# A change to a kernel

A Trainium2 kernel in raw Bass. Each change is traced through the code before it is run; then its result is given, and at the end why.

## The inputs

From the reference program:

~~~python
kernel_name = 'mk_prb_d2_jaxref_r8_f9c1cd'
~~~

The reference program's inputs, by name, type and shape:

~~~text
L0_attn_x: float32 [32, 256, 128]
L0_attn_Wq: float32 [128, 128]
L0_attn_bq: float32 [128]
L0_attn_Wdown: float32 [128, 32]
L0_attn_bdown: float32 [32]
L0_attn_Wup: float32 [32, 256]
L0_attn_bup: float32 [256]
L0_attn_Wout: float32 [128, 128]
L0_attn_bout: float32 [128]
L0_ffn_W_gate: float32 [128, 8]
L0_ffn_W_in: float32 [8, 128, 512]
L0_ffn_b_in: float32 [8, 512]
L0_ffn_W_out: float32 [8, 512, 128]
L0_ffn_b_out: float32 [8, 128]
L1_attn_W_in: float32 [128, 384]
L1_attn_b_in: float32 [384]
L1_attn_k0: float32 [1, 128, 128]
L1_attn_k1: float32 [1, 128, 128]
L1_attn_gamma: float32 [128]
L1_attn_beta: float32 [128]
L1_attn_W_out: float32 [128, 128]
L1_attn_b_out: float32 [128]
L1_ffn_gate_w: float32 [8, 128]
L1_ffn_w1: float32 [8, 128, 512]
L1_ffn_b1: float32 [8, 512]
L1_ffn_w2: float32 [8, 512, 128]
L1_ffn_b2: float32 [8, 128]
~~~

## The kernel

This version passes the check below. Parts that the changes do not touch are left out, as marked.

~~~python
import concourse.bass as bass
from concourse import mybir
from contextlib import ExitStack
P = 128
BATCH, TIME, D = 32, 256, 128
BLKS = TIME // P
NT = BATCH * BLKS
H, DH = 16, 8
LAT = 32
E, HID = 8, 512
MK = HID // P
FT = 256
FR = FT // P
NF = 2 * NT * P // FT + E - 1
NFL = NF
DR = D + 2
FILL = 8
NFILL = -(-NF * FT // (FILL * P))
TOKS = NT * P
TAPS = 128
SCALE = float(DH) ** -0.5
EPS = 1e-5
BIG = 3.0e38
C_ID, C_TRI, C_R8, C_THR, C_IOTA = 0, P, 2 * P, 2 * P + E, 2 * P + E + NT * P // FT
C_END = C_IOTA + NFL + 2
NTHR = NT * P // FT
W_Q, W_G0, W_O0, W_IN1, W_G1, W_O1, W_GAM, W_BET, W_END = 0, 128, 136, 264, 648, 656, 784, 785, 786
R_END = 1024
B_QKV, B_O0, B_IN1, B_O1, B_END = 0, 3 * D, 4 * D, 7 * D, 8 * D
WCAT = HID + MK * D + MK
NPAIR = NT // 2
NG = NT // 4
OWN = 11
T_FIRST = 10
QKV_APART = T_FIRST + 2
def tiles_of(b):
    f0, f1 = (7 * (b - T_FIRST + i) // 2 for i in range(2))
    return [f for f in range(max(f0, 0), min(f1, NF))]
FIRST = tuple((j, j + 16) for j in range(0, NT, 16))
ROWS_EARLY, ROWS_ACT = 3, 11
COUNTS_AT = 7
LAST_STEP = max(NPAIR + 2, T_FIRST + 2 * NF // 7)
def mixed_layers(nc, x, consts, w128, w32, rows, moe0, bout0, moe1, bout1, kpad0, kpad1, out):
    fp32, bf16, i32, u32 = mybir.dt.float32, mybir.dt.bfloat16, mybir.dt.int32, mybir.dt.uint32
    ALU, ACT, AX = mybir.AluOpType, mybir.ActivationFunctionType, mybir.AxisListType
    ds = bass.ds
    ctx = ExitStack()
    with ctx:
        def sb(name, shape, dt=fp32):
            return ctx.enter_context(nc.sbuf_tensor(name, shape, dt))
        def sem(name):
            return ctx.enter_context(nc.semaphore(name))
        def dram(name, shape, dt=fp32):
            return nc.dram_tensor(name, shape, dt, kind="Internal").ap()
# ... lines 55 to 60 left out
        X = sb("X", [P, NT, D])
        XN = sb("XN", [P, NT, DR])
        BG = sb("BG", [P, 16384])
        FF = sb("FF", [P, 8736])
        TPB = sb("TPB", [P, 3072 + FILL * DR])
# ... lines 66 to 90 left out
        tags = sb("tags", [P, 2, NT], u32)
        ident = cst[:, C_ID:C_ID + P]
        tri = cst[:, C_TRI:C_TRI + P]
        rank8 = cst[:, C_R8:C_R8 + E]
        thr = cst[:, C_THR:C_THR + NTHR]
        iota = cst[:, C_IOTA:C_IOTA + NFL]
        prod = BG[:, 0:8192].rearrange("p (s n) -> p s n", s=2)
        prodv = BG[:, 8192:12288]
        xp = BG[:, 12288:13312].rearrange("p (s n) -> p s n", s=4)
        S = BG[:, 13312:14336].rearrange("p (s n) -> p s n", s=2)
# ... lines 101 to 103 left out
        O = BG[:, 14432:14688]
        On = BG[:, 14688:15456].rearrange("p (s n) -> p s n", s=3)
        OT = BG[:, 15456:15712]
        Y0 = BG[:, 0:8192].rearrange("p (s c n) -> p s c n", s=4, c=8)
# ... lines 108 to 117 left out
        V = BG[:, 0:8192]
        X1 = BG[:, 8192:16384]
        R = X1.rearrange("p (j d) -> p j d", d=D)
# ... lines 121 to 130 left out
        HT = FF[:, 0:8192].rearrange("p (g n) -> p g n", g=NG)
        rws = TPB[0:1, 0:R_END]
        qkv = TPB[:, 0:3072].rearrange("p (s t n) -> p s t n", s=4, t=2)
        pat = TPB[:, 3072:3072 + FILL * DR]
        rts = [[a[:, i * 512:(i + 1) * 512].rearrange("p (j e) -> p j e", e=E) for i in range(7)] for a in (FF, TPB)]
# ... lines 136 to 138 left out
        ps = [ctx.enter_context(nc.psum_tensor(f"ps{i}", [P, 512], fp32)) for i in range(8)]
        psH = ps[0:4]
        psT, psY, psQ, psA = ps[4:8]
        psC = [psQ, psA]
        psS = [psH[2], psH[3]]
        psO = [psH[2], psH[3], psQ, psA]
        psV = [psT, psY, psH[0], psH[1]]
        psP = psA
        s_x = [sem(f"x_loaded{i}") for i in range(4)]
        s_cst = sem("weights_loaded")
# ... lines 149 to 163 left out
        s_zf = [sem(f"sorted_x{n}_filled") for n in range(2)]
        s_v = sem("vector_step")
        s_bf = sem("bout_loaded")
        s_bo3st = sem("bout_parts_stored")
# ... lines 168 to 180 left out
        s_route = sem("routed")
        s_sc = sem("rows_scattered")
        s_w = [sem(f"expert_tile_loaded{i}") for i in range(4)]
        s_xs = [sem(f"rows_loaded{i}") for i in range(4)]
        s_XT = sem("rows_transposed")
        s_xsT = sem("xsT_ready")
        s_H = sem("hidden_psum")
        s_gelu = sem("hidden_ready")
        s_Y = sem("expert_out_psum")
        s_yev = sem("expert_out_ready")
        s_ysc = [sem(f"expert_out_scattered{i}") for i in range(4)]
        s_yl = [sem(f"token_outputs_loaded{i}") for i in range(4)]
        s_xp = [sem(f"xp_loaded{i}") for i in range(4)]
        s_qps = sem("qkv_psum")
        s_qkv = sem("qkv_ready")
        s_pp = sem("pool_product_halves")
        s_own = sem("vector_products_ready")
        s_S = sem("scores_psum")
        s_sub = sem("scores_ready")
        s_exp = sem("probs_ready")
        s_pv = sem("values_weighted")
        s_on = sem("heads_ready")
        s_ot = sem("heads_transposed")
        s_otsb = sem("headsT_ready")
        s_ao = sem("attention_out_psum")
        s_xup = sem("attention_added")
        s_comb = sem("combined")
        s_resst = sem("x1_stored")
        s_resld = sem("x1_loaded")
        s_hg = sem("hn_ready")
        s_xnr = sem("layer1_rows_ready")
        s_rev = sem("reversed_times_ready")
        s_pps = sem("projection_psum")
        s_pev = sem("projection_ready")
        s_gps = sem("second_gate_psum")
        s_gev = sem("second_gate_ready")
        s_tp = [sem(f"toeplitz_loaded{i}") for i in range(3)]
# ... lines 218 to 232 left out
        YW = 8 * 2 * D
        def qkv_bank(m, t):
            return (psT, psY)[t] if m < QKV_APART else psQ
        def wait(eng, s, n):
            if n > 0:
                eng.wait_ge(s, n)
        def qk_product(eng, b, t, h0=0, n=H):
            q = qkv[:, b % 4, t, h0 * DH:(h0 + n) * DH].rearrange("p (h e) -> p h e", h=n)
            k = qkv[:, b % 4, t, D:2 * D].rearrange("p (g e) -> p g e", g=H)
            o = t * 2048 + h0 * D
            return eng.tensor_tensor(
                prod[:, b % 2, o:o + n * D].rearrange("p (h g e) -> p h g e", h=n, g=H),
                q[:, :, None, :].to_broadcast([P, n, H, DH]), k[:, None, :, :].to_broadcast([P, n, H, DH]), ALU.mult)
        @block.sync
        def _(sp):
# ... lines 248 to 251 left out
            def fill(layer, c):
                sp.dma_start(fill_v[layer][c, :, :], pat).then_inc(s_zf[layer], 16)
            def load_xp(m):
                wait(sp, s_qps, 2 * (m - 4) + 2)
                sp.dma_start(xp[:, m % 4, :], xt_pairs[m // 2, m % 2, :, :]).then_inc(s_xp[m % 4], 16)
# ... lines 257 to 270 left out
            def load_rows(layer, f):
                G = layer * NF + f
                sp.dma_start(xs[:, G % 4, :, :].rearrange("p r n -> p (r n)"), sx_v[layer][f, :, :])\
                    .then_inc(s_xs[G % 4], 16)
            def load_weights(layer, f):
                G = layer * NF + f
                e = sp.value_load(eid[0:1, f:f + 1], min_val=0, max_val=E - 1)
                sp.dma_start(wc[:, G % 4, :], moe[layer][ds(e, 1), :, :].rearrange("a p n -> p (a n)"))\
                    .then_inc(s_w[G % 4], 16)
                sp.dma_start(bo[0:3, G % 4, :], bo3_d[layer][:, ds(e * D, D)]).then_inc(s_w[G % 4], 16)
            def first_tiles(layer):
                sp.wait_ge(s_route, layer + 1)
                for f in range(4):
                    load_weights(layer, f)
                sp.wait_ge(s_sc, 16 * 2 * NT * (layer + 1))
                for f in range(4):
                    load_rows(layer, f)
            def tile_ahead(layer, f):
                sp.wait_ge(s_yev, layer * NF + f - 3)
                load_rows(layer, f)
                load_weights(layer, f)
            def store_out(i):
                sp.wait_ge(s_oev, 2 * i + 2)
                sp.wait_ge(s_comb, 8 + i + 1)
                k, b0 = i // 4, (i % 4) * 8
                sp.dma_start(out_v[:, k, b0:b0 + 8, :], R[:, 8 * i:8 * i + 8, :]).then_inc(s_out, 16)
            def load_outputs(layer):
# ... lines 298 to 300 left out
                for i in range(8):
                    if layer == 0 and i == 0:
                        sp.wait_ge(s_sub, NPAIR)
                    if layer == 1 and i == 0:
                        sp.wait_ge(s_cg, NG)
                    wait(sp, s_comb, 8 * layer + i - 3 if i >= 4 else 0)
                    sp.dma_start(Yr[layer][:, i % 4, :, :].rearrange("p c n -> p (c n)"),
                                 y_v[layer][:, i * YW:(i + 1) * YW]).then_inc(s_yl[i % 4], 16)
# ... lines 309 to 326 left out
            def conv_matrices(cv):
                for n in range(D // 8):
                    N = 16 * cv + n
                    wait(sp, s_cmm, N - 2)
                    if N == 2:
                        sp.wait_ge(s_gps, NG)
                    src = bass.AP(kpad[cv].tensor, n * (8 * 3 * TAPS) + cv, [[1, P], [3 * TAPS, 8], [1, 2 * P]])
                    sp.dma_start(tp[N % 3], src).then_inc(s_tp[N % 3], 16)
# ... lines 335 to 354 left out
        def _(pool):
            psteps = [0]
            def plink(ins):
                psteps[0] += 1
                ins.then_inc(s_pst, 1)
                pool.wait_ge(s_pst, psteps[0])
            plink(pool.memset(pat, 0.0))
            pool.iota(patr[:, :, D].bitcast(u32), [[1, FILL]], base=2 * TOKS, channel_multiplier=FILL).then_inc(s_pat, 1)
            for k in range(2):
                pool.iota(tags[:, k, :], [[2, NT]], base=k, channel_multiplier=2 * NT)
            def split(dst, src, left):
                plink(pool.tensor_copy(dst[:, 0, :], src))
                plink(pool.tensor_tensor(left, src, dst[:, 0, :], ALU.subtract))
                plink(pool.tensor_copy(dst[:, 1, :], left))
                plink(pool.tensor_tensor(left, left, dst[:, 1, :], ALU.subtract))
                plink(pool.tensor_copy(dst[:, 2, :], left))
# ... lines 371 to 390 left out
            def beside_tensor_engine(layer, n):
                if layer == 0:
                    if n >= 14 and n % 6 == 2:
                        b, half = divmod((n - 14) // 6, 2)
                        if half:
                            wait(pool, s_pv, b)
                        else:
                            pool.wait_ge(s_own, b + 2)
                elif n < 34:
                    if n >= 6 and n % 4 == 2:
# ... lines 401 to 403 left out
            def scatter(layer):
# ... lines 405 to 408 left out
                for k in range(2):
# ... lines 410 to 412 left out
                    for j in range(NT):
                        beside_tensor_engine(layer, k * NT + j)
                        pool.indirect_dma_start(
                            sorted_x[layer], bass.IndirectOffsetOnAxis(ap=idx[:, k, j:j + 1], axis=0),
                            XN[:, j, :], None).then_inc(s_sc, 16)
            def scatter_outputs(layer, f):
                G = layer * NF + f
                pool.wait_ge(s_yev, G + 1)
                for r in range(FR):
                    pool.indirect_dma_start(
                        y_d[layer], bass.IndirectOffsetOnAxis(ap=yidx[:, G % 4, r:r + 1], axis=0),
                        ys[:, G % 4, r * D:(r + 1) * D], None).then_inc(s_ysc[G % 4], 16)
            scatter(0)
            for b in range(OWN - 1, LAST_STEP + 1):
# ... lines 427 to 440 left out
        def _(act):
# ... lines 442 to 448 left out
            def copy_xT(layer, g):
                G = layer * NG + g
                act.wait_ge(s_tr, G + 1)
                if layer == 0:
                    wait(act, s_gate, G - 7)
                    wait(act, s_xtst[g % 8], 16 * (g // 8))
                    act.copy(xT0[:, g % 8, :], psH[g % 2][:, :]).then_inc(s_xt, 1)
                else:
                    act.copy(HT[:, g, :], psH[g % 4][:, :]).then_inc(s_xt, 1)
            def std_dev(n, j0, j1, norms):
                act.wait_ge(s_var, n)
                act.activation(sdev[:, 0:norms, j0:j1], var[:, 0:norms, j0:j1], ACT.Sqrt).then_inc(s_rstd, 1)
            def rows_T(layer, f):
                G = layer * NF + f
                act.wait_ge(s_XT, G + 1)
                wait(act, s_H, 2 * (G - 2) + 2)
                act.copy(xsT[:, G % 2, :], psT[:, 0:FT]).then_inc(s_xsT, 1)
            def gelus(layer, f):
                G = layer * NF + f
                wait(act, s_Y, G - 1)
                for m in range(MK):
                    if m % 2 == 0:
                        act.wait_ge(s_H, 2 * G + 1 + m // 2)
                    g = act.activation(hT[:, G % 2, m, :], psH[2 * (G % 2) + m // 2][:, (m % 2) * FT:(m % 2 + 1) * FT],
                                       ACT.Gelu, bias=wc[:, G % 4, HID + MK * D + m:HID + MK * D + m + 1])
                g.then_inc(s_gelu, 1)
            def expert_evac(layer, f):
                G = layer * NF + f
                act.wait_ge(s_Y, G + 1)
                wait(act, s_ysc[G % 4], 32 * (G // 4))
                act.copy(yidx[:, G % 4, :], xs[:, G % 4, :, D].bitcast(u32))
                for r in range(FR):
                    t = act.activation(ys[:, G % 4, r * D:(r + 1) * D], psY[:, r * D:(r + 1) * D], ACT.Copy,
                                       scale=xs[:, G % 4, r, D + 1:D + 2])
                t.then_inc(s_yev, 1)
            def evac_qkv(m, t):
                bank = qkv_bank(m, t)
                act.wait_ge(s_qps, 2 * m + t + 1)
                if t == 0:
                    wait(act, s_pv, m - 3)
                if m < OWN:
                    if t == 0:
                        wait(act, s_own, m - 1)
                    for dst, c in ((psH[m % 2][:, t * D:(t + 1) * D], 0), (qkv[:, m % 4, t, D:2 * D], D)):
                        act.copy(dst.rearrange("p (e h) -> p e h", e=DH),
                                 bank[:, c:c + D].rearrange("p (h e) -> p e h", e=DH))
                    act.copy(qkv[:, m % 4, t, 2 * D:3 * D], bank[:, 2 * D:3 * D]).then_inc(s_qkv, 1)
                else:
                    act.copy(qkv[:, m % 4, t, :], bank[:, 0:3 * D]).then_inc(s_qkv, 1)
            def pair_heads(b):
                act.wait_ge(s_ot, b + 1)
                wait(act, s_ao, b)
                act.copy(OT, psQ[:, 0:256]).then_inc(s_otsb, 1)
            def pair_exp(b):
                act.wait_ge(s_sub, b + 1)
                wait(act, s_pv, b)
                act.activation(psP[:, :], S[:, b % 2, :], ACT.Exp, scale=SCALE).then_inc(s_exp, 1)
            std_dev(1, *FIRST[0], 1)
            std_dev(2, *FIRST[1], 1)
            for g in range(8):
                copy_xT(0, g)
            std_dev(3, *FIRST[2], 1)
            for g in range(8, 12):
                copy_xT(0, g)
            std_dev(4, *FIRST[3], 1)
            for g in range(12, NG):
                copy_xT(0, g)
            act.wait_ge(s_inps, 1)
            win = w1s[:, W_IN1:W_IN1 + 3 * D]
            act.activation(win, win, ACT.Copy, scale=w1s[:, W_GAM:W_GAM + 1]).then_inc(s_gam, 1)
            for m in range(2):
                for t in range(2):
                    evac_qkv(m, t)
            act.wait_ge(s_rin, 1)
            act.activation(best[:, 4, :], best[:, 4, :], ACT.Exp).then_inc(s_ex, 1)
            for b in range(LAST_STEP + 1):
                tiles = tiles_of(b)
                if b == T_FIRST:
                    rows_T(0, 0)
                    rows_T(0, 1)
                for c in range(max(len(tiles), 3)):
                    if c < len(tiles):
                        gelus(0, tiles[c])
                    if c == 0 and 3 <= b < NPAIR + 3:
                        pair_heads(b - 3)
                    if c == 2 and b + 2 < NPAIR:
                        evac_qkv(b + 2, 0)
                    if c == (1 if b < T_FIRST else 2) and b < NPAIR:
                        pair_exp(b)
                    if c < len(tiles) and tiles[c] > 0:
                        expert_evac(0, tiles[c] - 1)
                    if c < len(tiles) and tiles[c] + 2 < NF:
                        rows_T(0, tiles[c] + 2)
                    if c < len(tiles) and tiles[c] == NF - 1:
                        expert_evac(0, NF - 1)
                    if c == 2 and b + 2 < NPAIR:
                        evac_qkv(b + 2, 1)
            def norm_rows(dst, j, n):
                return act.activation(dst, X[:, j, :], ACT.Identity, scale=rstd[:, n, j:j + 1], bias=shift[:, n, j:j + 1])
            for q in range(4):
                std_dev(5 + q, 16 * q, 16 * q + 16, 2)
# ... lines 550 to 553 left out
                for g in range(4 * q, 4 * q + 4):
                    wait(act, s_tr, NG + g - 1 if g >= 2 else 0)
                    for k in range(4):
                        t = norm_rows(xg[:, g % 2, k * D:(k + 1) * D], 4 * g + k, 1)
# ... lines 558 to 564 left out
            def reverse(g):
                act.copy(xT[:, g % 2, :].rearrange("p (k n) -> p k n", k=4),
                         HT[:, g, :].rearrange("p (k n) -> p k n", k=4)[:, :, ::-1]).then_inc(s_rev, 1)
# ... lines 568 to 593 left out
            def out_T(g):
                act.wait_ge(s_ctr, g + 1)
                wait(act, s_ops, g - 1)
                act.copy(xT[:, g % 2, :], psH[g % 2][:, :]).then_inc(s_cT, 1)
            for g in range(NG):
                out_T(g)
        @block.tensor
        def _(pe):
# ... lines 602 to 604 left out
            def key_value(row):
                kv = row.rearrange("p (g e) -> p g e", g=H)
                return ((0, kv[:, :, 0:DH]), (D, kv[:, :, DH:2 * DH].rearrange("p g e -> p e g")))
            for c0, w in key_value(w3s[:, P:P + 2 * D]):
                t = pe.matmul(psT[:, c0:c0 + D], w3s[:, 0:P], w, start=True, stop=True)
# ... lines 610 to 618 left out
            def transposes_and_gates(layer, wg):
# ... lines 620 to 624 left out
                def gates(g):
                    pe.wait_ge(s_xt, NG * layer + g + 1)
                    if layer == 0 and g == 12:
                        pe.wait_ge(s_inf, 1)
                    for k in range(4):
                        j = 4 * g + k
                        bank, c0 = (psQ, j * E) if j < 48 else (psA, (j - 48) * E)
                        n = min(P, 512 - c0)
                        src = xT0[:, g % 8, :] if layer == 0 else HT[:, g, :]
                        t = pe.matmul(bank[:, c0:c0 + n], src[:, k * P:(k + 1) * P],
                                      w1s[:, wg:wg + n], start=True, stop=True)
                    t.then_inc(s_gate, 1)
                for g in range(NG):
                    if layer == 0:
                        bank = psH[g % 2]
                        pe.wait_ge(s_xn, g + 1)
                        wait(pe, s_xt, g - 1)
                    else:
                        bank = psH[g % 4]
                        pe.wait_ge(s_hg, g + 1)
                        wait(pe, s_xt, NG + g - 3 if g >= 4 else 0)
                    for k in range(4):
                        src = XN[:, 4 * g + k, 0:D] if layer == 0 else xg[:, g % 2, k * D:(k + 1) * D]
                        t = pe.transpose(bank[:, k * P:(k + 1) * P], src, ident)
                    t.then_inc(s_tr, 1)
                    if g > 0:
                        gates(g - 1)
                gates(NG - 1)
            def route_counts(layer):
                pe.wait_ge(s_rank, layer + 1)
                pe.matmul(psA[:, 0:E], tri, small[:, 0, :], start=True, stop=True)
                pe.matmul(psA[:, E:2 * E], ones[:, :], small[:, 0, :], start=True, stop=True).then_inc(s_tot, 1)
            def rows_X(layer, f):
                G = layer * NF + f
                pe.wait_ge(s_xs[G % 4], 16 * (G // 4 + 1))
                wait(pe, s_xsT, G)
                for r in range(FR):
                    t = pe.transpose(psT[:, r * P:(r + 1) * P], xs[:, G % 4, r, 0:D], ident)
                t.then_inc(s_XT, 1)
            def hidden(layer, f):
                G = layer * NF + f
                pe.wait_ge(s_w[G % 4], 32 * (G // 4 + 1))
                pe.wait_ge(s_xsT, G + 1)
                wait(pe, s_gelu, G - 1)
                if G < 2:
                    pe.wait_ge((s_own, s_sub)[G], OWN)
                for m in range(MK):
                    t = pe.matmul(psH[2 * (G % 2) + m // 2][:, (m % 2) * FT:(m % 2 + 1) * FT],
                                  wc[:, G % 4, m * P:(m + 1) * P], xsT[:, G % 2, :], start=True, stop=True)
                    if m % 2 == 1:
                        t.then_inc(s_H, 1)
            def expert_out(layer, f):
                G = layer * NF + f
                pe.wait_ge(s_gelu, G + 1)
                wait(pe, s_yev, G)
                pe.matmul(psY[:, 0:FT].rearrange("p (r d) -> p r d", r=FR), ones3[:, :],
                          bo[:, G % 4, None, :].to_broadcast([P, FR, D]), start=True, stop=False)
                for r in range(FR):
                    for m in range(MK):
                        t = pe.matmul(psY[:, r * P:(r + 1) * P], hT[:, G % 2, m, r * P:(r + 1) * P],
                                      wc[:, G % 4, HID + m * D:HID + (m + 1) * D],
                                      start=False, stop=(r == FR - 1 and m == MK - 1))
                t.then_inc(s_Y, 1)
            def heads_T(b):
                pe.wait_ge(s_on, b + 1)
                pe.wait_ge(s_qkv, 2 * min(b + 5, NPAIR))
                wait(pe, s_xup, b)
                for t in range(2):
                    i = pe.transpose(psQ[:, t * P:(t + 1) * P], On[:, b % 3, t * P:(t + 1) * P], ident)
                i.then_inc(s_ot, 1)
            def heads_out(b):
                pe.wait_ge(s_otsb, b + 1)
                pe.matmul(psQ[:, 0:256].rearrange("p (t d) -> p t d", t=2), ones3[:, :],
                          b3[:, None, B_O0:B_O0 + D].to_broadcast([P, 2, D]), start=True, stop=False)
                for t in range(2):
                    i = pe.matmul(psQ[:, t * P:(t + 1) * P], OT[:, t * P:(t + 1) * P],
                                  w1s[:, W_O0:W_O0 + D], start=False, stop=(t == 1))
                i.then_inc(s_ao, 1)
            def sum_products(b):
                pe.wait_ge(s_own, b + 1)
                wait(pe, s_sub, b - 1)
                pr = prod[:, b % 2, :].rearrange("p (t e n) -> p e t n", t=2, e=DH)
                for e in range(DH):
                    t = pe.matmul(psS[b % 2][:, :].rearrange("p (t n) -> p t n", t=2), ident, pr[:, e, :, :],
                                  start=(e == 0), stop=(e == DH - 1))
                t.then_inc(s_S, 1)
            def qkv_tile(m, t):
                bank = qkv_bank(m, t)
                if t == 0:
                    pe.wait_ge(s_xp[m % 4], 16 * (m // 4 + 1))
                if m < QKV_APART:
                    wait(pe, s_qkv, 2 * m - 1 + t)
                else:
                    pe.wait_ge(s_qkv, 2 * m + t)
                    if t == 0:
                        wait(pe, s_xup, m - 4)
                pe.matmul(bank[:, 0:3 * D], ones3[:, :], b3[:, B_QKV:B_QKV + 3 * D], start=True, stop=False)
                pe.matmul(bank[:, 0:3 * D], xp[:, m % 4, t * P:(t + 1) * P], wqkv[:, :], start=False, stop=True)\
                    .then_inc(s_qps, 1)
            transposes_and_gates(0, W_G0)
            pe.wait_ge(s_set, 2)
            pe.wait_ge(s_b3, 32)
            for m in range(2):
                for t in range(2):
                    qkv_tile(m, t)
            route_counts(0)
            sum_products(0)
            pe.wait_ge(s_route, 1)
            for b in range(LAST_STEP + 1):
                tiles = tiles_of(b)
                if b == T_FIRST:
                    pe.wait_ge(s_qkv, 2 * QKV_APART)
                    rows_X(0, 0)
                for c in range(max(len(tiles), 3)):
                    if c == 1 and 3 <= b < NPAIR + 3:
                        heads_out(b - 3)
                    if c == 1 and b + 1 < OWN:
                        sum_products(b + 1)
                    if c < len(tiles) and tiles[c] + 1 < NF:
                        rows_X(0, tiles[c] + 1)
                    if c < len(tiles):
                        hidden(0, tiles[c])
                    if c == 0 and 3 <= b < NPAIR + 3:
                        heads_T(b - 3)
                    if c == 2 and b + 2 < NPAIR:
                        qkv_tile(b + 2, 0)
                    if c < len(tiles) and tiles[c] > 0:
                        expert_out(0, tiles[c] - 1)
                    if c < len(tiles) and tiles[c] == NF - 1:
                        expert_out(0, NF - 1)
                    if c == 2 and b + 2 < NPAIR:
                        qkv_tile(b + 2, 1)
            transposes_and_gates(1, W_G1)
            def project(u):
# ... lines 759 to 761 left out
                pe.matmul(bank[:, :].rearrange("p (j n) -> p j n", j=2), ones3[:, :],
                          b3[:, None, B_IN1:B_IN1 + 2 * D].to_broadcast([P, 2, 2 * D]), start=True, stop=False)
                for k in range(2):
                    c0 = (2 * (u % 2) + k) * P
# ... lines 766 to 770 left out
            def project_gate2(g):
                wait(pe, s_gev, g - 1)
                bank = psH[2 + g % 2]
                pe.matmul(bank[:, :].rearrange("p (k d) -> p k d", k=4), ones3[:, :],
                          b3[:, None, B_IN1 + 2 * D:B_IN1 + 3 * D].to_broadcast([P, 4, D]), start=True, stop=False)
                for k in range(4):
                    t = pe.matmul(bank[:, k * P:(k + 1) * P], HT[:, g, k * P:(k + 1) * P],
                                  w1s[:, W_IN1 + 2 * D:W_IN1 + 3 * D], start=False, stop=(k == 3))
                t.then_inc(s_gps, 1)
# ... lines 780 to 790 left out
            def convolution(cv):
                diag = P if cv == 0 else 0
                for n in range(D // 8):
                    N = 16 * cv + n
                    pe.wait_ge(s_tp[N % 3], 16 * (N // 3 + 1))
                    wait(pe, s_cev, N - 1)
                    for k in range(8):
                        col, bank = 512 * n + 64 * k, psC[n % 2]
                        n0, n1 = (2 * NT, NT + NT // 2) if k < 7 else (NT, NT // 2)
                        c0 = k * NT + NT // 2
                        pe.matmul(bank[:, k * NT:k * NT + n0], tp[N % 3][:, k, diag:diag + P], V[:, col:col + n0],
# ... lines 802 to 817 left out
            def out_tiles_T(g):
                pe.wait_ge(s_cg, g + 1)
                wait(pe, s_cT, g - 1)
                for k in range(4):
                    t = pe.transpose(psH[g % 2][:, k * P:(k + 1) * P], X[:, 4 * g + k, :], ident)
                t.then_inc(s_ctr, 1)
            def out_project(g):
                pe.wait_ge(s_cT, g + 1)
                wait(pe, s_oev, g - 3)
                bank = psO[g % 4]
                pe.matmul(bank[:, :].rearrange("p (k d) -> p k d", k=4), ones3[:, :],
                          b3[:, None, B_O1:B_O1 + D].to_broadcast([P, 4, D]), start=True, stop=False)
                for k in range(4):
                    t = pe.matmul(bank[:, k * P:(k + 1) * P], xT[:, g % 2, k * P:(k + 1) * P],
                                  w1s[:, W_O1:W_O1 + D], start=False, stop=(k == 3))
                t.then_inc(s_ops, 1)
# ... lines 834 to 839 left out
        def _(dve):
            steps = [0]
            def mark(ins):
                steps[0] += 1
                ins.then_inc(s_v, 1)
                return steps[0]
            def link(ins):
                dve.wait_ge(s_v, mark(ins))
            def stats_of(src, j0, j1, loads=False):
                for j in range(j0, j1):
                    if loads and j % 16 == 0:
                        dve.wait_ge(s_x[j // 16], 16)
                    t = dve.bn_stats(stats[:, j, :], src[:, j, :])
                link(t)
            def variance(j0, j1, norms):
                me, qe, mo, qo = (stats[:, j0:j1, i] for i in (1, 2, 4, 5))
                mn, rv, tm = mean[:, j0:j1], rawv[:, j0:j1], tmp[:, 0, j0:j1]
                dve.tensor_tensor(mn, me, mo, ALU.add)
                dve.tensor_tensor(rv, qe, qo, ALU.add)
                link(dve.tensor_tensor(tm, me, mo, ALU.subtract))
                link(dve.scalar_tensor_tensor(out=tm, in0=tm, scalar=0.25, in1=tm, op0=ALU.mult, op1=ALU.mult))
                link(dve.scalar_tensor_tensor(out=rv, in0=rv, scalar=1.0 / D, in1=tm, op0=ALU.mult, op1=ALU.add))
                t = dve.tensor_scalar(var[:, 0, j0:j1], rv, 1.0, EPS, ALU.mult, ALU.add)
                if norms == 2:
                    t = dve.tensor_scalar(var[:, 1, j0:j1], rv, 1.0 + EPS, EPS * EPS, ALU.mult, ALU.add)
                t.then_inc(s_var, 1)
            def inverse_root(n, j0, j1, norms):
                r, v, t, sd = (a[:, 0:norms, j0:j1] for a in (rstd, var, tmp, sdev))
                dve.wait_ge(s_var, n)
                dve.wait_ge(s_rstd, n)
                link(dve.reciprocal(r, sd))
                link(dve.tensor_tensor(t, r, r, ALU.mult))
                link(dve.scalar_tensor_tensor(out=t, in0=t, scalar=-0.5, in1=v, op0=ALU.mult, op1=ALU.mult))
                link(dve.scalar_tensor_tensor(out=r, in0=t, scalar=1.5, in1=r, op0=ALU.add, op1=ALU.mult))
                return dve.scalar_tensor_tensor(
                    out=shift[:, 0:norms, j0:j1], in0=mean[:, None, j0:j1].to_broadcast([P, norms, j1 - j0]), scalar=-0.5,
                    in1=r, op0=ALU.mult, op1=ALU.mult)
            def norm_rows(j):
                return dve.tensor_scalar(XN[:, j, 0:D], X[:, j, :], rstd[:, 0, j:j + 1], shift[:, 0, j:j + 1],
                                         ALU.mult, ALU.add)
            def normalise(j0, j1):
                for j in range(j0, j1):
                    t = norm_rows(j)
                    if j % 4 == 3:
                        t.then_inc(s_xn, 1)
            m1, m2, k1, k2, ta, tb = (best[:, i, :] for i in range(6))
            base, tot, nt, end, off = (small[:, i, :] for i in range(1, 6))
            def bt(ap, n):
                return ap[:, :, None].to_broadcast([P, NT, n])
            def be(ap):
                return ap[:, None, :].to_broadcast([P, NT, E])
            def route_scores(layer):
# ... lines 892 to 894 left out
                if layer == 0:
                    rt_L = rts[0][0]
                    dve.tensor_copy(rt_L[:, 0:48, :], first)
                    link(dve.tensor_copy(rt_L[:, 48:NT, :], rest))
                else:
                    rt_X, ratio = rts[1][6], best[:, 5, :]
                    dve.tensor_tensor(rt_X[:, 0:48, :], first, ratio[:, 0:48, None].to_broadcast([P, 48, E]), ALU.mult)
                    link(dve.tensor_tensor(rt_X[:, 48:NT, :], rest, ratio[:, 48:NT, None].to_broadcast([P, 16, E]),
                                           ALU.mult))
                    link(dve.tensor_reduce(m1, rt_X, AX.X, ALU.max))
                    link(dve.tensor_tensor(rt_X, rt_X, bt(m1, E), ALU.subtract))
                    dve.sem_inc(s_rin, 1)
            def route_softmax():
                rt_L, rt_X = rts[1][0], rts[1][6]
                dve.wait_ge(s_ex, 2)
                link(dve.tensor_reduce(m1, rt_X, AX.X, ALU.add))
                link(dve.reciprocal(m2, m1))
                link(dve.tensor_tensor(rt_L, rt_X, bt(m2, E), ALU.mult))
            def route_best(layer, n):
                rt_L, oh1, oh2, t0 = rts[layer][0:4]
                m, k, oh = ((m1, k1, oh1), (m2, k2, oh2))[n]
                link(dve.tensor_reduce(m, rt_L, AX.X, ALU.max))
                link(dve.tensor_tensor(t0, rt_L, bt(m, E), ALU.is_equal))
                link(dve.tensor_tensor(t0, t0, be(rank8), ALU.mult))
                link(dve.tensor_reduce(k, t0, AX.X, ALU.max))
                link(dve.tensor_tensor(oh, be(rank8), bt(k, E), ALU.is_equal))
                if n == 0:
                    link(dve.scalar_tensor_tensor(out=rt_L, in0=oh, scalar=-BIG, in1=rt_L, op0=ALU.mult, op1=ALU.add))
            def route_weights(layer):
                if layer == 0:
                    dve.wait_ge(s_ex, 1)
                    link(dve.tensor_scalar(tb, ta, 1.0, None, ALU.add))
                    link(dve.reciprocal(wt[:, 0, :], tb))
                    link(dve.tensor_tensor(wt[:, 1, :], ta, wt[:, 0, :], ALU.mult))
                else:
                    link(dve.tensor_tensor(ta, m1, m2, ALU.add))
                    link(dve.tensor_scalar(ta, ta, 1e-9, None, ALU.add))
                    link(dve.reciprocal(tb, ta))
                    dve.tensor_tensor(wt[:, 0, :], m1, tb, ALU.mult)
                    link(dve.tensor_tensor(wt[:, 1, :], m2, tb, ALU.mult))
            def route_ranks(layer):
                _, oh1, oh2, _, Mk, C, _ = rts[layer]
                if layer == 0:
                    link(dve.tensor_tensor(ta, m2, m1, ALU.subtract))
                    dve.sem_inc(s_rin, 1)
                link(dve.tensor_tensor(Mk, oh1, oh2, ALU.add))
                for e in range(E):
                    sc = dve.tensor_tensor_scan(C[:, :, e], ones[:, 0:NT], Mk[:, :, e], 0.0, ALU.mult, ALU.add)
                link(sc)
                dve.tensor_copy(small[:, 0, :], C[:, NT - 1, :]).then_inc(s_rank, 1)
            def route_offsets(layer):
# ... lines 946 to 948 left out
                cmp = rcmp[:, 0:E * NTHR].rearrange("p (e q) -> p e q", e=E)
                link(dve.tensor_tensor(cmp, tot[:, :, None].to_broadcast([P, E, NTHR]),
                                       thr[:, None, :].to_broadcast([P, E, NTHR]), ALU.is_gt))
                link(dve.tensor_reduce(nt, cmp, AX.X, ALU.add))
                link(dve.tensor_tensor_scan(end, ones[:, 0:E], nt, 0.0, ALU.mult, ALU.add))
                link(dve.tensor_tensor(off, end, nt, ALU.subtract))
                link(dve.tensor_scalar(off, off, float(FT), -1.0, ALU.mult, ALU.add))
                link(dve.tensor_tensor(off, off, base, ALU.add))
                link(dve.tensor_tensor(C, C, be(off), ALU.add))
            def route_rows(layer):
                rt_L, oh1, oh2, t0, _, C, _ = rts[layer]
                rcmp = rcmps[layer]
                for k, oh in ((0, oh1), (1, oh2)):
                    link(dve.tensor_tensor(t0, C, oh, ALU.mult))
                    link(dve.tensor_reduce(ta, t0, AX.X, ALU.add))
                    link(dve.tensor_copy(idx[:, k, :], ta))
                dve.sem_inc(s_rows, 1)
                ecmp = rcmp[:, 0:NFL * E].rearrange("p (f e) -> p f e", e=E)
                link(dve.tensor_tensor(ecmp, iota[:, :, None].to_broadcast([P, NFL, E]),
                                       end[:, None, :].to_broadcast([P, NFL, E]), ALU.is_ge))
                ef = rt_L.rearrange("p j e -> p (j e)")[:, 0:NFL]
                link(dve.tensor_reduce(ef, ecmp, AX.X, ALU.add))
                dve.tensor_scalar(eid[:, :], ef, float(E - 1), None, ALU.min).then_inc(s_route, 1)
            def own_product(b):
                dve.wait_ge(s_qkv, 2 * b + 2)
                n = DH // 2
                for t in range(2):
                    for e0 in (0, n):
                        q = psH[b % 2][:, t * D + e0 * H:t * D + (e0 + n) * H].rearrange("p (e h) -> p e h", e=n)
                        k = qkv[:, b % 4, t, D + e0 * H:D + (e0 + n) * H].rearrange("p (e g) -> p e g", e=n)
                        o = t * 2048 + e0 * H * H
                        i = dve.tensor_tensor(
                            prod[:, b % 2, o:o + n * H * H].rearrange("p (e h g) -> p e h g", e=n, h=H),
                            q[:, :, :, None].to_broadcast([P, n, H, H]), k[:, :, None, :].to_broadcast([P, n, H, H]),
                            ALU.mult)
                i.then_inc(s_own, 1)
            def scores(b):
                S3 = S[:, b % 2, :].rearrange("p (n g) -> p n g", g=H)
                if b < OWN:
                    dve.wait_ge(s_S, b + 1)
                    raw = psS[b % 2][:, :].rearrange("p (n g) -> p n g", g=H)
                else:
                    dve.wait_ge(s_pp, 2 * (b - OWN) + 2)
                    link(dve.tensor_reduce(S[:, b % 2, :], prod[:, b % 2, :].rearrange("p (n d) -> p n d", d=DH),
                                           AX.X, ALU.add))
                    raw = S3
                wait(dve, s_sub, b)
                link(dve.tensor_reduce(Mx, raw, AX.X, ALU.max))
                dve.tensor_tensor(S3, raw, Mx[:, :, None].to_broadcast([P, 2 * H, H]), ALU.subtract).then_inc(s_sub, 1)
            def add_heads(b):
                dve.wait_ge(s_ao, b + 1)
                xv = X[:, 2 * b:2 * b + 2, :].rearrange("p a d -> p (a d)")
                dve.tensor_tensor(xv, xv, psQ[:, 0:256], ALU.add).then_inc(s_xup, 1)
            def weighted(b):
                dve.wait_ge(s_exp, b + 1)
                summed = mark(dve.tensor_reduce(Sm, psP[:, :].rearrange("p (n g) -> p n g", g=H), AX.X, ALU.add))
                for t in range(2):
                    v = qkv[:, b % 4, t, 2 * D:3 * D].rearrange("p (e g) -> p e g", e=DH)
                    for h0 in (0, H // 2):
                        n, o, so = H // 2, t * 2048 + h0 * D, t * 256 + h0 * H
                        i = dve.tensor_tensor(
                            prodv[:, o:o + n * D].rearrange("p (h e g) -> p h e g", h=n, e=DH),
                            psP[:, so:so + n * H].rearrange("p (h g) -> p h g", h=n)[:, :, None, :]
                            .to_broadcast([P, n, DH, H]),
                            v[:, None, :, :].to_broadcast([P, n, DH, H]), ALU.mult)
                i.then_inc(s_pv, 1)
                dve.wait_ge(s_v, summed)
                inverted = mark(dve.reciprocal(Rc, Sm))
                if b >= 2:
                    add_heads(b - 2)
                dve.wait_ge(s_pv, b + 1)
                reduced = mark(dve.tensor_reduce(O, prodv.rearrange("p (n g) -> p n g", g=H), AX.X, ALU.add))
                dve.wait_ge(s_v, max(inverted, reduced))
                wait(dve, s_ot, b - 2)
                dve.tensor_tensor(On[:, b % 3, :].rearrange("p (n e) -> p n e", e=DH), O.rearrange("p (n e) -> p n e", e=DH),
                                  Rc[:, :, None].to_broadcast([P, 2 * H, DH]), ALU.mult).then_inc(s_on, 1)
            def combine(layer, dst, i):
                dve.wait_ge(s_yl[i % 4], 16 * (2 * layer + i // 4 + 1))
                y = Yr[layer][:, i % 4, :, :]
                dv = dst[:, 8 * i:8 * i + 8, :]
                link(dve.tensor_tensor(dv, dv, y[:, :, D:2 * D], ALU.add))
                dve.tensor_tensor(dv, dv, y[:, :, 0:D], ALU.add).then_inc(s_comb, 1)
                dve.wait_ge(s_comb, 8 * layer + i + 1)
            dve.memset(ones[:, :], 1.0)
            dve.memset(b3[:, :], 0.0)
            for a in (bo[:, :, :], ones3[:, :]):
                i = dve.memset(a, 0.0)
            link(i)
            dve.memset(ones3[0:3, :], 1.0).then_inc(s_b3set, 1)
            dve.wait_ge(s_w3, 16)
            dve.tensor_copy(bdn[:, :], w3s[:, P + 2 * D:P + 2 * D + 1].to_broadcast([LAT, P])).then_inc(s_set, 1)
            def first_stats(n):
                stats_of(X, *FIRST[n], loads=True)
                variance(*FIRST[n], 1)
            def first_rows(n):
                link(inverse_root(n + 1, *FIRST[n], 1))
                normalise(*FIRST[n])
# ... lines 1046 to 1058 left out
                first_rows(n)
            route_scores(0)
            route_best(0, 0)
            route_best(0, 1)
            route_ranks(0)
            route_weights(0)
            route_offsets(0)
            route_rows(0)
            for s in range(8):
                dve.wait_ge(s_xtst[s], 16 * (NG // 8))
            own_product(0)
            dve.wait_ge(s_bo3st, 32)
            dve.wait_ge(s_b3xst, 16)
            for b in range(NPAIR + 1):
                if b + 1 < OWN:
                    own_product(b + 1)
                if b < NPAIR:
                    scores(b)
                if b >= 1:
                    weighted(b - 1)
            for b in range(NPAIR - 2, NPAIR):
                add_heads(b)
            dve.wait_ge(s_xup, NPAIR)
            for q in range(4):
                for i in (2 * q, 2 * q + 1):
                    combine(0, X, i)
                stats_of(X, 16 * q, 16 * q + 16)
                variance(16 * q, 16 * q + 16, 2)
                inverse_root(5 + q, 16 * q, 16 * q + 16, 2).then_inc(s_shift, 1)
            ratio = best[:, 5, :]
            link(dve.tensor_tensor(ratio, rstd[:, 0, :], rstd[:, 1, :], ALU.mult))
            link(dve.tensor_tensor(ratio, ratio, var[:, 1, :], ALU.mult))
            dve.wait_ge(s_shift, 4)
            for q in range(4):
                for j in range(16 * q + (ROWS_ACT if q < 3 else 0), 16 * q + 16):
                    t = norm_rows(j)
                if q % 2 == 1:
# ... lines 1096 to 1107 left out
            for g in range(NG):
                dve.wait_ge(s_gps, g + 1)
                dve.tensor_copy(X2j[:, 4 * g:4 * g + 4, :], psH[2 + g % 2][:, :].rearrange("p (j n) -> p j n", j=4))\
                    .then_inc(s_gev, 1)
            def conv_gate(cv, n, gate):
                dve.wait_ge(s_cmm, 16 * cv + n + 1)
                sl = slice(512 * n, 512 * n + 512)
                dve.tensor_tensor(V[:, sl], psC[n % 2][:, :], gate[:, sl], ALU.mult).then_inc(s_cev, 1)
            dve.wait_ge(s_pev, NT // 2)
            dve.wait_ge(s_gev, NG)
# ... lines 1118 to 1129 left out
            def block_out(g):
                dve.wait_ge(s_ops, g + 1)
                rv = R[:, 4 * g:4 * g + 4, :].rearrange("p a d -> p (a d)")
                dve.tensor_tensor(rv, rv, psO[g % 4][:, :], ALU.add).then_inc(s_oev, 1)
# ... lines 1134 to 1141 left out
def kernel(**inputs):
# ... lines 1143 to 1147 left out
    consts = _np.concatenate([
        _np.eye(P), _np.triu(_np.ones((P, P)), 1), _np.tile(_np.arange(E, 0, -1), (P, 1)),
        _np.tile(FT * _np.arange(NTHR), (P, 1)), _np.tile(_np.arange(NFL), (P, 1)),
        -1.0 * (_np.arange(P)[:, None] >= [[1, 2]])], 1).astype(_np.float32)
    def experts(w_in, b_in, w_out):
        return _np.concatenate([w_in, w_out.reshape(E, MK, P, D).transpose(0, 2, 1, 3).reshape(E, P, MK * D),
                                b_in.reshape(E, MK, P).transpose(0, 2, 1)], 2)
    def padded(k):
        return _np.pad(k, ((0, 0), (TAPS, TAPS)))
    arrays = {
        "x": a["L0_attn_x"],
        "consts": consts,
        "w128": _np.concatenate([a["L0_attn_Wq"], a["L0_ffn_W_gate"], a["L0_attn_Wout"], a["L1_attn_W_in"],
                                 a["L1_ffn_gate_w"].T, a["L1_attn_W_out"], a["L1_attn_gamma"][:, None],
                                 a["L1_attn_beta"][:, None]], 1),
        "w32": _np.concatenate([a["L0_attn_Wdown"].T, a["L0_attn_Wup"], a["L0_attn_bdown"][:, None]], 1),
        "rows": _np.concatenate([a["L0_attn_bq"], a["L0_attn_bup"], a["L0_attn_bout"], a["L1_attn_b_in"],
# ... lines 1165 to 1174 left out
    args = [nc.dram_tensor(k, v.shape, _mybir.dt.from_np(v.dtype), kind="ExternalInput").ap()
            for k, v in arrays.items()]
    out = nc.dram_tensor("out_0", (BATCH, TIME, D), _mybir.dt.float32, kind="ExternalOutput").ap()
# ... lines 1178 to 1180 left out
~~~

## The check

Each version is built for the chip and then run in the instruction-level simulator with its race detector on. The run must end, and the outputs must be finite and agree with the reference within bounds. A version can fail by a data race, a semaphore race, a deadlock, NaN or inf, wrong values, a read of memory that it has not written, or a refusal by the build. The simulator fills memory that was never written with NaN and refuses most reads of bytes that still belong to an earlier tile.

## Change 1, to the kernel above

~~~diff
--- before.py
+++ after.py
@@ -33,6 +33,7 @@
 OWN = 11
 T_FIRST = 10
 QKV_APART = T_FIRST + 2
+BY_PE = (0, 2, 4, 6, 8)
 def tiles_of(b):
     f0, f1 = (7 * (b - T_FIRST + i) // 2 for i in range(2))
     return [f for f in range(max(f0, 0), min(f1, NF))]
@@ -196,6 +197,7 @@
         s_pp = sem("pool_product_halves")
         s_own = sem("vector_products_ready")
         s_S = sem("scores_psum")
+        s_vs = sem("values_psum")
         s_sub = sem("scores_ready")
         s_exp = sem("probs_ready")
         s_pv = sem("values_weighted")
@@ -488,8 +490,8 @@
                     wait(act, s_pv, m - 3)
                 if m < OWN:
                     if t == 0:
-                        wait(act, s_own, m - 1)
-                    for dst, c in ((psH[m % 2][:, t * D:(t + 1) * D], 0), (qkv[:, m % 4, t, D:2 * D], D)):
+                        wait(act, s_own, m)
+                    for dst, c in ((psH[0][:, t * D:(t + 1) * D], 0), (qkv[:, m % 4, t, D:2 * D], D)):
                         act.copy(dst.rearrange("p (e h) -> p e h", e=DH),
                                  bank[:, c:c + D].rearrange("p (h e) -> p e h", e=DH))
                     act.copy(qkv[:, m % 4, t, 2 * D:3 * D], bank[:, 2 * D:3 * D]).then_inc(s_qkv, 1)
@@ -708,6 +710,13 @@
                     t = pe.matmul(psS[b % 2][:, :].rearrange("p (t n) -> p t n", t=2), ident, pr[:, e, :, :],
                                   start=(e == 0), stop=(e == DH - 1))
                 t.then_inc(s_S, 1)
+            def sum_values(m):
+                pe.wait_ge(s_pv, m + 1)
+                wait(pe, s_on, m - 1)
+                for g in range(H):
+                    t = pe.matmul(psH[1][:, 0:2 * D], ident, prodv[:, g * 2 * D:(g + 1) * 2 * D],
+                                  start=(g == 0), stop=(g == H - 1))
+                t.then_inc(s_vs, 1)
             def qkv_tile(m, t):
                 bank = qkv_bank(m, t)
                 if t == 0:
@@ -732,8 +741,11 @@
             pe.wait_ge(s_route, 1)
             for b in range(LAST_STEP + 1):
                 tiles = tiles_of(b)
+                if b - 2 in BY_PE:
+                    sum_values(b - 2)
                 if b == T_FIRST:
                     pe.wait_ge(s_qkv, 2 * QKV_APART)
+                    pe.wait_ge(s_on, BY_PE[-1] + 1)
                     rows_X(0, 0)
                 for c in range(max(len(tiles), 3)):
                     if c == 1 and 3 <= b < NPAIR + 3:
@@ -974,7 +986,7 @@
                 n = DH // 2
                 for t in range(2):
                     for e0 in (0, n):
-                        q = psH[b % 2][:, t * D + e0 * H:t * D + (e0 + n) * H].rearrange("p (e h) -> p e h", e=n)
+                        q = psH[0][:, t * D + e0 * H:t * D + (e0 + n) * H].rearrange("p (e h) -> p e h", e=n)
                         k = qkv[:, b % 4, t, D + e0 * H:D + (e0 + n) * H].rearrange("p (e g) -> p e g", e=n)
                         o = t * 2048 + e0 * H * H
                         i = dve.tensor_tensor(
@@ -1002,25 +1014,39 @@
             def weighted(b):
                 dve.wait_ge(s_exp, b + 1)
                 summed = mark(dve.tensor_reduce(Sm, psP[:, :].rearrange("p (n g) -> p n g", g=H), AX.X, ALU.add))
+                by_pe = b in BY_PE
                 for t in range(2):
                     v = qkv[:, b % 4, t, 2 * D:3 * D].rearrange("p (e g) -> p e g", e=DH)
                     for h0 in (0, H // 2):
                         n, o, so = H // 2, t * 2048 + h0 * D, t * 256 + h0 * H
-                        i = dve.tensor_tensor(
-                            prodv[:, o:o + n * D].rearrange("p (h e g) -> p h e g", h=n, e=DH),
-                            psP[:, so:so + n * H].rearrange("p (h g) -> p h g", h=n)[:, :, None, :]
-                            .to_broadcast([P, n, DH, H]),
-                            v[:, None, :, :].to_broadcast([P, n, DH, H]), ALU.mult)
+                        w = psP[:, so:so + n * H].rearrange("p (h g) -> p h g", h=n)
+                        if by_pe:
+                            o = t * D + h0 * DH
+                            i = dve.tensor_tensor(
+                                prodv.rearrange("p (g n) -> p g n", g=H)[:, :, o:o + n * DH]
+                                .rearrange("p g (h e) -> p g h e", h=n),
+                                w.rearrange("p h g -> p g h")[:, :, :, None].to_broadcast([P, H, n, DH]),
+                                v.rearrange("p e g -> p g e")[:, :, None, :].to_broadcast([P, H, n, DH]), ALU.mult)
+                        else:
+                            i = dve.tensor_tensor(
+                                prodv[:, o:o + n * D].rearrange("p (h e g) -> p h e g", h=n, e=DH),
+                                w[:, :, None, :].to_broadcast([P, n, DH, H]),
+                                v[:, None, :, :].to_broadcast([P, n, DH, H]), ALU.mult)
                 i.then_inc(s_pv, 1)
                 dve.wait_ge(s_v, summed)
                 inverted = mark(dve.reciprocal(Rc, Sm))
                 if b >= 2:
                     add_heads(b - 2)
+                if by_pe:
+                    dve.wait_ge(s_v, inverted)
+                    return
                 dve.wait_ge(s_pv, b + 1)
                 reduced = mark(dve.tensor_reduce(O, prodv.rearrange("p (n g) -> p n g", g=H), AX.X, ALU.add))
                 dve.wait_ge(s_v, max(inverted, reduced))
+                by_sums(b, O)
+            def by_sums(b, o):
                 wait(dve, s_ot, b - 2)
-                dve.tensor_tensor(On[:, b % 3, :].rearrange("p (n e) -> p n e", e=DH), O.rearrange("p (n e) -> p n e", e=DH),
+                dve.tensor_tensor(On[:, b % 3, :].rearrange("p (n e) -> p n e", e=DH), o.rearrange("p (n e) -> p n e", e=DH),
                                   Rc[:, :, None].to_broadcast([P, 2 * H, DH]), ALU.mult).then_inc(s_on, 1)
             def combine(layer, dst, i):
                 dve.wait_ge(s_yl[i % 4], 16 * (2 * layer + i // 4 + 1))
@@ -1074,6 +1100,9 @@
                     own_product(b + 1)
                 if b < NPAIR:
                     scores(b)
+                if b - 2 in BY_PE:
+                    dve.wait_ge(s_vs, BY_PE.index(b - 2) + 1)
+                    by_sums(b - 2, psH[1][:, 0:2 * D])
                 if b >= 1:
                     weighted(b - 1)
             for b in range(NPAIR - 2, NPAIR):
~~~

### Trace

1. The diff in order.
 - `BY_PE = (0, 2, 4, 6, 8)`: pairs whose weighted values PE sums.
 - New semaphore `s_vs`.
 - ACT `evac_qkv`: for `m < OWN`, t = 0, the wait goes from `s_own >= m - 1` to `s_own >= m`, and the q copy goes from `psH[m % 2]` to `psH[0]`.
 - PE: new `sum_values(m)`, which reads `prodv` and writes `psH[1][:, 0:256]`, with waits on `s_pv` and `s_on`.
 - PE main loop: calls `sum_values(b - 2)`, and at b = 10 waits for `s_on >= 9`.
 - DVE `own_product`: q is read from `psH[0]`.
 - DVE `weighted`: for BY_PE pairs a (g, h, e) product layout, and a return before the reduce. New `by_sums`.
 - DVE main loop: waits for `s_vs`, then `by_sums(b - 2, psH[1])`.

2. Shapes of the PE sum. `prodv` is 8192:12288 of `BG`, 4096 columns. With H = 16 it splits into 16 blocks of 256. The offsets `t * D + h0 * DH` are 0, 64, 128 and 192, each 8 heads × 8 = 64 wide, so they fill 256 per g. The slice `prodv[:, g * 2 * D:(g + 1) * 2 * D]` matches each block. The output is 256 fp32 in one bank, a start on g = 0 and a stop on g = 15. DVE reads weights from PSUM and v from SBUF, one PSUM tensor input. In `by_sums`, o is PSUM and `Rc` is SBUF, again one. All operands are legal.

3. `psH[1]` ownership. Sums run for pairs 0, 2, 4, 6, 8 at b = 2, 4, 6, 8, 10. `sum_values(2)` waits for `s_on >= 1`, which covers `by_sums(0)`, the previous reader. Expert tile 0 writes banks `psH[0]` and `psH[1]` at b = 10, after `s_on >= 9`, which includes pair 8. Layer 0 transposes used `psH[g % 2]`, and PE needs `s_pv >= 1` much later. The bank is guarded.

4. `prodv` and `Rc` reuse. The DVE loop at b = 2 runs `scores(2)`, then waits for `s_vs >= 1`, then `by_sums(0)`, then `weighted(1)`. `weighted(1)` overwrites `prodv` only after that `s_vs` wait, and the sum is then complete. Its reciprocal overwrites `Rc` after the read by `by_sums(0)`, with the product instructions and a semaphore wait on `summed` between them. `s_on` order stays 0, 1, 2, so `heads_T` counts hold.

5. `psH[0]` now has a single buffer. Could ACT overwrite q before DVE has read it? The evacuation of pair m waits for `s_own >= m`, which own_product(m - 1) supplies. The write is guarded. The cost of that guard is a dependence on DVE one pair earlier, so its first trips need running.

6. First trips of the ACT wait. For m = 0, t = 0: `wait(act, s_own, 0)` emits nothing. For m = 1, t = 0: formerly `m - 1` = 0, no wait; now `wait(act, s_own, 1)` emits a real wait for one increment. Both calls sit in ACT's prologue: `for m in range(2): for t in range(2): evac_qkv(m, t)`. After them come `act.wait_ge(s_rin, 1)` and `act.activation(best[:, 4, :], ..., ACT.Exp).then_inc(s_ex, 1)`.

7. Who raises `s_own` to 1? The printed increment is `i.then_inc(s_own, 1)` in `own_product`, and its first call is `own_product(0)` on DVE. What precedes it there: `route_scores(0)`, two `route_best`, `route_ranks(0)`, `route_weights(0)`, `route_offsets(0)`, `route_rows(0)`, the `s_xtst` waits, and then `own_product(0)`.

8. Does DVE reach it without ACT's Exp? `route_weights(0)` opens with `dve.wait_ge(s_ex, 1)`. `s_ex` 1 comes from the Exp of step 6, and that instruction follows evac_qkv(1, 0) in ACT's stream. The Trainium skill's PSUM page describes the ScalarE queue as strict FIFO, so Exp cannot pass the blocked copy. The cycle is:
 - ACT waits for `s_own >= 1` before evac_qkv(1, 0) and hence before Exp.
 - DVE waits for `s_ex >= 1` before `own_product(0)`.

9. Could another increment break the cycle? The only other use of `s_ex` shown is `dve.wait_ge(s_ex, 2)` in `route_softmax`, for layer 1, which lies beyond this point. The value being waited for is the exponential of `best[:, 4]`, `ta`, which `route_ranks(0)` on DVE produced. DVE can raise `s_rin` to 1, but ACT never comes to that wait. Left-out parts of `route_scores` and `route_offsets` have no printed sign of an `s_own` increment, and `own_product` is the product that `s_own` counts. Pool only waits on `s_own` in the printed part. Nothing breaks the cycle.

10. Was it closed before the change? Formerly ACT's m = 1 copies went to `psH[1]` without waiting for DVE, so Exp ran and DVE proceeded. The later trips would be acceptable: evac_qkv(2, 0) inside the loop needs `s_own >= 2`, and DVE issues `own_product(1)` before `scores(0)` at b = 0. Only the prologue trip is fatal.

11. Does something else fail earlier? Up to the stall, ACT performs evac_qkv(0, t) into `psH[0]`, as in the old code for m = 0. DVE performs the same routing steps, and `sum_values` is not reached because PE needs `s_route >= 1`, which is also behind the stuck DVE. No changed access runs before the stall that the old version lacked, so neither a race nor a bad value has an earlier place.

12. Weighing. The new PE summation looks sound in layout, bank and ordering. The one-character tightening of the `s_own` wait creates a two-engine cycle in the prologue, present on every schedule. The forecast is a deadlock at evac_qkv(1, 0) on ACT against `route_weights(0)` on DVE.

Verdict before the run: it deadlocks (chance of passing: 2 in 100).

### Result

The version deadlocked.

~~~text
DeadlockException: Deadlock detected!
simulate(): machine quiescent with 49 timeline(s) still parked — deadlock:
  core 0 I-131: parked on SemWait { wait: SyncWait { sync_type: semaphore, id: 173, ant_name: Some("qkv_psum"), wait_mode: sem_ge_imm, wait_value: Some(6), wait_reg: None }, receive_overhead_ns: 0 }
  core 0 I-13757: parked on SemWait { wait: SyncWait { sync_type: semaphore, id: 140, ant_name: Some("gate_exp"), wait_mode: sem_ge_imm, wait_value: Some(1), wait_reg: None }, receive_overhead_ns: 7 }
  core 0 I-3379: parked on SemWait { wait: SyncWait { sync_type: semaphore, id: 144, ant_name: Some("row_indices_ready"), wait_mode: sem_ge_imm, wait_value: Some(1), wait_reg: None }, receive_overhead_ns: 8 }
  core 0 I-5361: parked on SemWait { wait: SyncWait { sync_type: semaphore, id: 176, ant_name: Some("vector_products_ready"), wait_mode: sem_ge_imm, wait_value: Some(1), wait_reg: None }, receive_overhead_ns: 8 }
[cut]
~~~

## Trying a fix

Step 8 found it. The message parks I-13757 on "gate_exp" >= 1, the DVE wait in `route_weights(0)`, and I-5361 on "vector_products_ready" >= 1, the ACT wait in `evac_qkv(1, 0)`. The list is cut. Exp must precede the second evacuation; the single-buffer guard stays.

~~~diff
--- before.py
+++ after.py
@@ -522,6 +522,7 @@
                 for t in range(2):
                     evac_qkv(m, t)
-            act.wait_ge(s_rin, 1)
-            act.activation(best[:, 4, :], best[:, 4, :], ACT.Exp).then_inc(s_ex, 1)
+                if m == 0:
+                    act.wait_ge(s_rin, 1)
+                    act.activation(best[:, 4, :], best[:, 4, :], ACT.Exp).then_inc(s_ex, 1)
             for b in range(LAST_STEP + 1):
                 tiles = tiles_of(b)
~~~

Exp now follows only pair 0's evacuation. `qkv_tile(1, 1)` needs `s_qkv >= 2`, so PE still reaches `route_counts(0)`; DVE finishes routing and `own_product(0)`, which frees ACT for pair 1. Later trips find `s_own >= m` raised one DVE step earlier. The risk is a left-out wait on `s_qkv` above 2 during routing, or a fault in the PE sums that the stall hid; their counts and layouts agree in the printed lines. Chance of passing: 87 in 100.

The patched version passed the check.

The run confirms that the cycle is gone; the patched version was not run on a chip. The patch cures the fault and gives up pair 1's evacuation ahead of the Exp. "the ACT wait" is unsettled for I-5361: PE's `sum_products(0)` also waits for 1. "one DVE step earlier" is false: `own_product(m - 1)` raises `s_own` to m in DVE step m - 2, the step in which ACT waits. One of the two risks that the forecast named rested on left-out lines.

## Why change 1 failed

The code decides it: ACT and DVE each put a wait ahead of the increment that the other needs. Before the change, pair 1's q had its own bank, `psH[1]`, and its threshold `m - 1` was 0, so the helper issued no wait. A chip would hang too; the Trainium skill's page on debugging hangs lists unsatisfiable semaphore waits as a cause.

The trace in hindsight. The forecast was right, and steps 6 to 8 decided it. Step 11 names the wrong wait in "`sum_values` is not reached because PE needs `s_route >= 1`": PE stops earlier, in `sum_products(0)`, at `pe.wait_ge(s_own, b + 1)`, which is 1. Step 12 is false in "one-character tightening": the edit drops ` - 1` and moves the threshold by 1, from 0 to 1 at m = 1. Step 9 rested partly on left-out lines of `route_scores` and `route_offsets`; the parked waits at 1 settle that no hidden increment broke the cycle. The patched version keeps the PE sums of steps 2 to 4, and the check found no fault in them.

To carry over. When a wait is added or its threshold rises, as when a double buffer becomes single, evaluate the trips, above all the first ones where the old wait was absent, and check whether the awaited producer itself waits, directly or through other engines, for an instruction queued later on the waiting engine.
